# Score pass: source-block masks packed four tiles per buffer slot, one per 32-partition group, with matching `far` table, loads and lane constants

A Trainium2 kernel in raw Bass, reviewed for correctness before it was run.

## The reference

~~~python
import numpy as np
import jax
import jax.numpy as jnp
def _softmax(x, axis=-1):
    return jax.nn.softmax(x, axis=axis)
def _gelu(x):
    return jax.nn.gelu(x, approximate=True)
def _silu(x):
    return jax.nn.silu(x)
def _sigmoid(x):
    return jax.nn.sigmoid(x)
def _layernorm(x, axis=-1, eps=1e-05):
    m = jnp.mean(x, axis=axis, keepdims=True)
    v = jnp.var(x, axis=axis, keepdims=True)
    return (x - m) / jnp.sqrt(v + eps)
def _scatter_add(tgt, idx, src, axis=0):
    return tgt.at[idx].add(src)
def _segment_sum(src, seg, n):
    return jax.ops.segment_sum(src, seg, n)
kernel_name = 'mk_gnn_resnorm_d2_gnn_r32_d3fb3a'
def setup_inputs(seed: int=0):
    np.random.seed(seed)
    _w = jnp.asarray
    def _rec_inputs():
        import jax
        import jax.numpy as jnp
        _gk = jax.random.key(seed)
        x = -0.0003713 + 1 * jax.random.normal(jax.random.fold_in(_gk, 1), (3125, 128), jnp.float32)
        _s = jax.random.randint(jax.random.fold_in(_gk, 2), (50000,), 0, 3125, jnp.int32)
        _d = jax.random.randint(jax.random.fold_in(_gk, 3), (50000,), 0, 3125, jnp.int32)
        _loop = jnp.arange(3125, dtype=jnp.int32)
        src = jnp.concatenate([_s, _d, _loop])
        dst = jnp.concatenate([_d, _s, _loop])
        _o = jnp.argsort(dst, stable=True)
        src = src[_o]
        dst = dst[_o]
        edge_attr_64 = 0.000155561 + 1.00019 * jax.random.normal(jax.random.fold_in(_gk, 12), (103125, 64), jnp.float32)
        edge_weight = jax.random.uniform(jax.random.fold_in(_gk, 14), (103125,), jnp.float32, 0.0, 1)
        return (x, src, dst, edge_attr_64, edge_weight)
    x, src, dst, edge_attr_64, edge_weight = _rec_inputs()
    def _L0_gnn_setup():
        import jax, jax.numpy as jnp
        import numpy as np
        N_NODES = 3125
        D = 128
        N_EDGES = 50000
        NUM_LAYERS = 3
        key = jax.random.key(seed)
        k1, k2, k3, k4 = jax.random.split(key, 4)
        ebds = jax.random.normal(k1, (N_NODES, D), dtype=jnp.float32)
        edge_val = jax.random.uniform(k2, (N_EDGES,), dtype=jnp.float32)
        edge_row = jax.random.randint(k3, (N_EDGES,), 0, N_NODES, dtype=jnp.int32)
        edge_col = jax.random.randint(k4, (N_EDGES,), 0, N_NODES, dtype=jnp.int32)
        return {'ebds': ebds, 'edge_val': edge_val, 'edge_row': edge_row, 'edge_col': edge_col, 'num_layers': NUM_LAYERS}
    _L0_gnn_all = _L0_gnn_setup()
    _L0_gnn_in = {k: v for k, v in _L0_gnn_all.items() if k in ()}
    del _L0_gnn_all
    def _L1_gnn_setup():
        import jax, jax.numpy as jnp
        import numpy as np
        N_NODES, N_EDGES = (50000, 18750)
        NODE_DIM, EDGE_DIM = (128, 64)
        H, HD = (4, 32)
        key = jax.random.key(seed)
        k = jax.random.split(key, 6)
        node_features = jax.random.normal(k[0], (N_NODES, NODE_DIM), jnp.float32)
        edge_indices = jax.random.randint(k[1], (2, N_EDGES), 0, N_NODES, jnp.int32)
        edge_features = jax.random.normal(k[2], (N_EDGES, EDGE_DIM), jnp.float32)
        W_node = jax.random.normal(k[3], (H * HD, NODE_DIM), jnp.float32) / np.sqrt(NODE_DIM).astype(np.float32)
        W_edge = jax.random.normal(k[4], (H * HD, EDGE_DIM), jnp.float32) / np.sqrt(EDGE_DIM).astype(np.float32)
        a = jax.random.normal(k[5], (H, 3 * HD), jnp.float32)
        return {'node_features': node_features, 'edge_indices': edge_indices, 'edge_features': edge_features, 'W_node': W_node, 'W_edge': W_edge, 'a': a}
    _L1_gnn_all = _L1_gnn_setup()
    _L1_gnn_in = {k: v for k, v in _L1_gnn_all.items() if k in ('W_node', 'W_edge', 'a')}
    del _L1_gnn_all
    return {'x': x, 'src': src, 'dst': dst, 'edge_attr_64': edge_attr_64, 'edge_weight': edge_weight, 'L1_gnn_W_node': _L1_gnn_in['W_node'], 'L1_gnn_W_edge': _L1_gnn_in['W_edge'], 'L1_gnn_a': _L1_gnn_in['a']}
def reference(x, src, dst, edge_attr_64, edge_weight, L1_gnn_W_node, L1_gnn_W_edge, L1_gnn_a):
    import jax
    import jax.numpy as jnp
    def _L0_gnn_ref(ebds, edge_val, edge_row, edge_col, num_layers):
        import jax, jax.numpy as jnp
        import numpy as np
        N_NODES = 3125
        D = 128
        N_EDGES = 50000
        NUM_LAYERS = 3
        n = ebds.shape[0]
        def spmm(x):
            msgs = edge_val[:, None] * x[edge_col]
            return jax.ops.segment_sum(msgs, edge_row, num_segments=n)
        acc = ebds
        cur = ebds
        for _ in range(num_layers):
            cur = spmm(cur)
            acc = acc + cur
        return acc
    def _L1_gnn_ref(node_features, edge_indices, edge_features, W_node, W_edge, a):
        import jax, jax.numpy as jnp
        import numpy as np
        N_NODES, N_EDGES = (50000, 18750)
        NODE_DIM, EDGE_DIM = (128, 64)
        H, HD = (4, 32)
        num_nodes = node_features.shape[0]
        num_edges = edge_indices.shape[1]
        h = (node_features @ W_node.T).reshape(num_nodes, H, HD)
        e = (edge_features @ W_edge.T).reshape(num_edges, H, HD)
        src, tgt = (edge_indices[0], edge_indices[1])
        h_src = h[src]
        h_tgt = h[tgt]
        att_in = jnp.concatenate([h_src, h_tgt, e], axis=-1)
        att = jnp.sum(att_in * a, axis=-1)
        att = jnp.where(att > 0, att, 0.2 * att)
        m = jnp.maximum(jax.ops.segment_max(att, tgt, num_segments=num_nodes), 0.0)
        ex = jnp.exp(att - m[tgt])
        ones = jnp.ones((num_edges,), node_features.dtype)
        deg = jax.ops.segment_sum(ones, tgt, num_segments=num_nodes)
        denom = jax.ops.segment_sum(ex, tgt, num_segments=num_nodes) + (num_edges - deg)[:, None] * jnp.exp(-m)
        w = ex / denom[tgt]
        h_prime = jax.ops.segment_sum(w[:, :, None] * h_src, tgt, num_segments=num_nodes)
        return h_prime.reshape(num_nodes, H * HD)
    edge_index = jnp.stack([src, dst])
    x = _layernorm(x + _L0_gnn_ref(x, edge_weight, src, dst, 3), axis=-1)
    x = _layernorm(x + _L1_gnn_ref(x, edge_index, edge_attr_64, L1_gnn_W_node, L1_gnn_W_edge, L1_gnn_a), axis=-1)
    return x
_drawn_inputs = setup_inputs
def setup_inputs(seed=0):
    import zlib
    import numpy as np
    out = dict(_drawn_inputs(seed))
    spreads = {}
    factors = {}
    for name, (base, spread) in spreads.items():
        noise = np.random.default_rng([zlib.crc32(name.encode()), seed]).standard_normal(out[name].shape)
        drawn = base * np.exp(spread * noise) if base else spread * noise
        out[name] = jnp.asarray(drawn.astype(out[name].dtype))
    for name, factor in factors.items():
        out[name] = (out[name] * factor).astype(out[name].dtype)
    return out
~~~

## The kernel before

This version passed the check below.

Parts that the change does not touch are left out, as marked.

~~~python
from contextlib import ExitStack
import numpy as np
import concourse.bass as bass
from concourse import mybir
F32, BF16, F16, I32, I16 = (mybir.dt.float32, mybir.dt.bfloat16, mybir.dt.float16, mybir.dt.int32, mybir.dt.int16)
ALU, ACT = mybir.AluOpType, mybir.ActivationFunctionType
AX = mybir.AxisListType
P = 128
N, D, E, DE = 3125, 128, 103125, 64
H, HD = 4, 32
NB = -(-N // P)
NL = N - (NB - 1) * P
NP = NB * P
RS = 112
SH = 31
HE = SH * P
NH = -(-E // HE)
NG = NH // 2
SG = 2 * SH
NT = NH * SH
LP, LU = divmod(E - (NH - 1) * HE, SH)
RW = -(-E // P)
RF, RL = divmod(E, RW)
LAYERS = 3
GW = D + 2 * H
MW = D + H + 1
TBL = NP + 2 * P
EPS = 1e-5
BANK = 512
BPB = BANK // P
U = 64
HP = U // 2
W1, WR = 375, 275
assert W1 * WR == E and RF == P - 1 and RL >= U
HIP = NB + 1
REC = 6
NCH = -(-NB // 4)
PC = 5
NPC = NB // PC
RING = 6
UNITS = [(k, u, min(2, SH - u)) for k in range(2) for u in range(0, SH, 2)]
CHUNKS = [UNITS[i:i + BPB] for i in range(0, len(UNITS), BPB)]
NC = len(CHUNKS)
NE = NG * NC
EPRE = 3 * NC
EPB = 4
ER = 4
DR = 5
RR = 3
LB = 4
SETS = U // 4
UP = float(2 ** 14)
FAR = -float(2 ** 127)
GONE = 3.0e38
TPG = 5
SPH = -(-SH // TPG)
CUT = (0, 12, 24, 25)
assert NE - EPRE == EPB * 20 and NPC * PC == NB
def build(nc, x, src, dst, edge_attr, edge_weight, w_node, w_edge, att, out):
    ctx = ExitStack()
    def dram(name, shape, dt):
        return nc.dram_tensor(name, shape, dt, kind="Internal").ap()
    rec_d = dram("rec_d", (P * RW + U, REC), BF16)
    adj = dram("adj", (NB, P, HIP * P), F32)
    lh_d = dram("lh_d", (NB, P, 2 * U * 2), BF16)
    slp = dram("slp", (2, NT, P), BF16)
    z_d = dram("z_d", (E + U, H), F32)
    g_x = [dram(f"g_x{l}", (TBL, D), F32) for l in range(LAYERS + 1)]
    g_h, g_max, g_sum = dram("g_h", (TBL, GW), F32), dram("g_max", (TBL, H), F32), dram("g_sum", (TBL, MW), F32)
    with ctx:
        def sb(name, shape, dt, c=ctx):
            return c.enter_context(nc.sbuf_tensor(name, shape, dt))
        ident, ones = sb("ident", [P, P], F32), sb("ones", [P, P], F32)
        iota_lo, iota_hi = sb("iota_lo", [P, P], BF16), sb("iota_hi", [P, HIP], BF16)
        Jb, J16 = sb("Jb", [P, U], BF16), sb("J16", [P, U], F16)
        lane, dnode = sb("lane", [P, 1], F32), sb("dnode", [P, NB], F32)
        far = sb("far", [P, H, NB], BF16)
        acat, wn, we2 = sb("acat", [P, 3, H], F32), sb("wn", [P, D], F32), sb("we2", [P, 2, DE], F32)
        wext, wedge = sb("wext", [P, GW], F32), sb("wedge", [P, 2 * H], F32)
        st = sb("st", [P, 4, NB], F32)
        junk = sb("junk", [P, D], F32)
        bad, flag = sb("bad", [P, 3], F32), sb("flag", [P, 1], I32)
        off = sb("off", [P, NB], I32)
        negb = sb("negb", [P, NB, U], BF16)
        sdst = sb("sdst", [P, NB, H], F32)
        Tp, tps = sb("Tp", [P, 3, H, NB], BF16), sb("tps", [P, 2, BPB, H], F32)
        sc8 = sb("sc8", [P, 2, BPB, 2 * H], F32)
        xs, xa = sb("xs", [P, NB, D], F32), sb("xa", [P, NB, D], F32)
        mid = ExitStack()
        elog = sb("elog", [P, NT, H], F32, mid)
        with ExitStack() as early:
            ea = sb("ea", [P, 2, 2, SH, DE], F32, early)
# ... lines 93 to 108 left out
            with ExitStack() as c:
                L = [sb(f"L{i}", [P, HP, P], BF16, c) for i in range(LB)]
                Hw = [sb(f"Hw{i}", [P, 3, HP, 2, HIP], BF16, c) for i in range(2)]
                Hh = sb("Hh", [P, 2, HP, HIP], BF16, c)
                recs = sb("recs", [P, RR, U, REC], BF16, c)
                Z = sb("Z", [P, 2, 5, P], BF16, c)
                dup = sb("dup", [P, 3, 5, U, 2], BF16, c)
                rows = [sb(f"rows{i}", [P, 8, BPB, P], F32, c) for i in range(2)]
        with ExitStack() as c:
            pieces = sb("pieces", [P, RING, PC, BANK], F32, c)
            yT, x1T = sb("yT", [P, 2, BANK], F32, c), sb("x1T", [P, 2, BANK], F32, c)
            xb = sb("xb", [P, NB, D], F32, c)
            src_t = sb("src_t", [P, NT], I32, c)
            lohi_i, lohi_f = sb("lohi_i", [P, 2, NT], I32, c), sb("lohi_f", [P, 2, NT], F32, c)
            slt = sb("slt", [P, 2, 7, P], BF16, c)
            lob, hib = sb("lob", [P, 4, HE], BF16, c), sb("hib", [P, 3, HE], BF16, c)
            sel = sb("sel", [P, 2, SH, H], F32, c)
        with ExitStack() as c:
            g_w = sb("g_w", [P, NT], F32, c)
            g_back = sb("g_back", [P, LAYERS, NB, D], F32, c)
            g_x1T = sb("g_x1T", [P, P], F32, c)
            hx = sb("hx", [P, NB, GW], F32, c)
            g_src, g_dst = sb("g_src", [P, NT], I32, c), sb("g_dst", [P, NT], I32, c)
            g_ki, g_so = sb("g_ki", [P, 2], I32, c), sb("g_so", [P, 1], I32, c)
            g_key = sb("g_key", [P, 4], F32, c)
            g_trash, g_zero = sb("g_trash", [P, 1], F32, c), sb("g_zero", [P, GW], F32, c)
            g_low, g_same = sb("g_low", [P, P], F32, c), sb("g_same", [P, P], F32, c)
            g_diag, g_tmp = sb("g_diag", [P, H, P], F32, c), sb("g_tmp", [P, H, P], F32, c)
            g_a, g_b = sb("g_a", [P, GW], F32, c), sb("g_b", [P, GW], F32, c)
            g_old, g_msg, g_new = (sb(f"g_{n}", [P, GW], F32, c) for n in ("old", "msg", "new"))
            g_s = sb("g_s", [P, 4, H], F32, c)
# ... lines 140 to 144 left out
            Lq = [sb(f"Lq{i}", [P, HP, P], F16, c) for i in range(2)]
            Hq = sb("Hq", [P, 2, HP, HIP], F16, c)
            Hx = [sb(f"Hx{i}", [P, 2, HP, H, HIP], F16, c) for i in range(2)]
            lhd = sb("lhd", [P, 3, 2, U, 2], BF16, c)
            zr = sb("zr", [P, 3, U, H], F32, c)
            am = sb("am", [P, 2, H, U], F32, c)
            am2, ex = sb("am2", [P, 2, H, U], F32, c), sb("ex", [P, 2, H, U], F32, c)
            Z16 = sb("Z16", [P, 2, 2, H, P], F16, c)
            wdup = sb("wdup", [P, 2, 2 * H, U, 2], F16, c)
            mx, sm = sb("mx", [P, 2, H], F32, c), sb("sm", [P, 3, H], F32, c)
            fm, fe = sb("fm", [P, 2, 2, H], F32, c), sb("fe", [P, 2, 2, H], F32, c)
            miss = sb("miss", [P, NB], F32, c)
            scale = sb("scale", [P, NB, H], F32, c)
            oT, on = sb("oT", [P, P], F32, c), sb("on", [P, D], F32, c)
        bank = [ctx.enter_context(nc.psum_tensor(f"bank{i}", [P, BANK], F32)) for i in range(8)]
        names = """consts clears ld_f ld_d ld_s ld_w ld_wt ld_x ea0 ea1 diag_ready fb_ps fb_sb bad_sb bad_ps flag_ready
            wp1 wp2 wp3 wr1 wr2 ints rec_out rowi_ready dr0 dr1 dr2 dr3 dr4 dr_used off_ready wt_ps wt_sb
            eaT_ps eaT_sb eaT_used elog_sb
            recs0 recs1 recs2 z_dve z_act clean j_ps dup_sb dup0 dup1 dup2 lh_ready oct_ps oct_sb adj0 adj1
            ld_st ld_sc lohi_sb lohi_ps slt_sb slp_out pc0 pc1 pc2 pc3 pc4 pc5 pc_used yT_sb yt_ps xb_sb y3_sb less_ready squares
            var_ready std_ready x1_ready x1T_ps x1T_sb h_ps h_sb part_ready
            bc0 bc1 bc2 bc3 bh0 bh1 bh2 lt_ready p4_ps p4_sb  z_ready z_out z_pad pad_out
            zr0 zr1 zr2 lhd0 lhd1 lhd2 s1_sb e_sb zhi_sb zlo_sb q_ps wdup_sb hx_ready set_ps set_sb pr_ps oT_sb t_ps fin_sb y_sb outs scale_sb
            g_init g_ld g_zeroed g_x0 g_keys g_bc g_in0 g_in1 g_in2 g_in3 g_in4 g_armed g_msgs g_arg g_ex g_tot g_news g_out
            g_done g_back g_hr g_fin g_emn g_x1 g_T g_Ts g_h g_hs""".split()
        s = {n: ctx.enter_context(nc.semaphore(n)) for n in names}
        e_rows = lambda t: t[0:RF * RW].rearrange("(r w) -> r w", w=RW)
        e_rest = lambda t: t[RF * RW:E].rearrange("(r w) -> r w", r=1)
        i16 = lambda a: a.bitcast(I16).rearrange("p (n k) -> p n k", k=2)[:, :, 0]
        ANY_LAYERS = [("spmm", g_x[l], g_x[l + 1], 2) for l in range(LAYERS)]
        ANY_ATT = [("max", g_h, g_max, 3), ("sum", g_h, g_sum, 3)]
        passes = ANY_LAYERS + ANY_ATT
        def edge_tiles(eng, tiles, edges, signal):
            full = NH - 1
            split = lambda a: a.rearrange("p (h u) -> p h u", u=SH)
            eng.dma_start(split(tiles)[:, 0:full, :],
                          edges[0:full * HE].rearrange("(h p u) -> p h u", p=P, u=SH)).then_inc(signal, 16)
            last = edges[full * HE:E]
            eng.dma_start(tiles[0:LP, full * SH:NT], last[0:LP * SH].rearrange("(p u) -> p u", u=SH)).then_inc(signal, 16)
            eng.dma_start(tiles[LP:LP + 1, full * SH:full * SH + LU],
                          last[LP * SH:LP * SH + LU].rearrange("(o u) -> o u", o=1)).then_inc(signal, 16)
        def blocks_of(c):
            return range(4 * c, min(NB, 4 * c + 4))
        block = ctx.enter_context(nc.Block())
        @block.sync
        def _(sp):
            sp.wait_ge(s["clears"], 4)
            firsts = dst[0:E].rearrange("(r w) -> r w", w=W1)[:, 0:1]
            for k in range(3):
                r0, r1 = k * P, min(WR, (k + 1) * P)
                sp.dma_start(fcol[0:r1 - r0, k:k + 1], firsts[r0:r1, :], allow_slow_non_contiguous=True).then_inc(s["ld_f"], 16)
            def load_rows(a, t, n):
                sp.dma_start(a[0:RS, 0:RW], e_rows(t)[0:RS, :]).then_inc(s[n], 16)
                sp.dma_start(a[RS:RF, 0:RW], e_rows(t)[RS:RF, :]).then_inc(s[n], 16)
                sp.dma_start(a[RF:RF + 1, 0:RL], e_rest(t)).then_inc(s[n], 16)
            load_rows(dst_h, dst, "ld_d")
            sp.dma_start(dst_h[0:RS, RW:RW + U], e_rows(dst)[1:RS + 1, 0:U]).then_inc(s["ld_d"], 16)
            sp.dma_start(dst_h[RS:RF - 1, RW:RW + U], e_rows(dst)[RS + 1:RF, 0:U]).then_inc(s["ld_d"], 16)
            sp.dma_start(dst_h[RF - 1:RF, RW:RW + U], e_rest(dst)[:, 0:U]).then_inc(s["ld_d"], 16)
            load_rows(w_r, edge_weight, "ld_w")
            load_rows(src_r, src, "ld_s")
            for h in range(H):
                sp.dma_start(acat[h * HD:(h + 1) * HD, :, h], att[h, :].rearrange("(k d) -> d k", k=3),
                             allow_slow_non_contiguous=True).then_inc(s["ld_wt"], 16)
            sp.dma_start(wn[:, :], w_node).then_inc(s["ld_wt"], 16)
            for k in range(2):
                sp.dma_start(we2[:, k, :], w_edge).then_inc(s["ld_wt"], 16)
            def load_attr(g):
                buf, last = g % 2, g == NG - 1
# ... lines 214 to 217 left out
                if last:
                    rest = edge_attr[(NH - 1) * HE:E, :]
                    sp.dma_start(ea[0:LP, buf, 1, :, :].rearrange("p u d -> p (u d)"),
                                 rest[0:LP * SH, :].rearrange("(p u) d -> p (u d)", u=SH)).then_inc(s[f"ea{buf}"], 16)
                    sp.dma_start(ea[LP:LP + 1, buf, 1, 0:LU, :].rearrange("p u d -> p (u d)"),
                                 rest[LP * SH:LP * SH + LU, :].rearrange("(o u) d -> o (u d)", o=1)).then_inc(s[f"ea{buf}"], 16)
            load_attr(0)
            load_attr(1)
            sp.wait_ge(s["consts"], 4)
            sp.dma_start(xs[:, 0:NB - 1, :], x[0:(NB - 1) * P, :].rearrange("(b p) d -> p b d", p=P)).then_inc(s["ld_x"], 16)
            for r0, r1 in ((0, 48), (48, NL)):
                sp.dma_start(xs[r0:r1, NB - 1, :], x[(NB - 1) * P + r0:(NB - 1) * P + r1, :]).then_inc(s["ld_x"], 16)
            sp.dma_start(rec_d[P * RW:P * RW + U, :].rearrange("(o u) f -> o (u f)", o=1), zrec[0:1, :]).then_inc(s["rec_out"], 16)
            sp.wait_ge(s["wp3"], 1)
# ... lines 232 to 250 left out
                    sp.wait_ge(s["oct_sb"], 8 * (j + 1))
                    for c in range(2):
                        for d in range(2):
                            r0 = c * U + d * HIP
                            d0 = d * U + c * HP
                            sp.dma_start(adj[j, d0:d0 + HP, :].rearrange("d (i n) -> i d n", n=P),
                                         rows[j % 2][r0:r0 + HIP, :, :, :].rearrange("i o v n -> i (o v) n")).then_inc(s[f"adj{j % 2}"], 16)
            def load_piece(n):
                c, q = n // NPC % NCH, n % NPC
                if n >= RING:
                    sp.wait_ge(s["pc_used"], n - RING + 1)
                w = len(blocks_of(c)) * P
                sp.dma_start(pieces[:, n % RING, :, 0:w], adj[q * PC:(q + 1) * PC, :, c * BANK:c * BANK + w].rearrange("j p n -> p j n"))\
                    .then_inc(s[f"pc{n % RING}"], 16)
            def load_half(h):
                b, d = h % 4, h % 3
                if h >= 4:
                    sp.wait_ge(s["p4_ps"], (h - 3) * SPH)
                sp.dma_start(lob[:, b, :], slp[0, h * SH:(h + 1) * SH, :].rearrange("(o t) e -> o (t e)", o=1)
                             .broadcast_to([P, HE])).then_inc(s[f"bc{b}"], 16)
                if h >= 3:
                    sp.wait_ge(s["p4_ps"], (h - 2) * SPH)
                sp.dma_start(hib[:, d, :], slp[1, h * SH:(h + 1) * SH, :].rearrange("(o t) e -> o (t e)", o=1)
                             .broadcast_to([P, HE])).then_inc(s[f"bh{d}"], 16)
            def layers():
                sp.wait_ge(s["elog_sb"], NG)
                sp.wait_ge(s["adj0"], 64 * (NB - NB // 2))
                sp.wait_ge(s["adj1"], 64 * (NB // 2))
                for k in range(3):
                    sp.wait_ge(s[f"dup{k}"], 16 * len(range(k, NB, 3)))
                for n in range(RING):
                    load_piece(n)
                sp.wait_ge(s["ld_sc"], 1)
                edge_tiles(sp, src_t[:, :], src, s["ld_st"])
                for n in range(RING, RING + 5):
                    load_piece(n)
                sp.wait_ge(s["slt_sb"], 14)
                for k in range(2):
                    for q in range(7):
                        r = min(P, NT - q * P)
                        sp.dma_start(slp[k, q * P:q * P + r, :], slt[0:r, k, q, :]).then_inc(s["slp_out"], 16)
                for n in range(RING + 5, LAYERS * NCH * NPC - 12):
                    load_piece(n)
# ... lines 294 to 298 left out
            def store_half(h):
                sp.wait_ge(s["z_ready"], h + 1)
                a = elog[:, h * SH:(h + 1) * SH, :]
                n = P if h < NH - 1 else LP
                sp.dma_start(z_d[h * HE:h * HE + n * SH, :].rearrange("(p u) f -> p (u f)", u=SH),
                             a[0:n, :, :].rearrange("p u f -> p (u f)")).then_inc(s["z_out"], 16)
                if h == NH - 1:
                    sp.dma_start(z_d[E - LU:E, :].rearrange("(o u) f -> o (u f)", o=1),
                                 a[LP:LP + 1, 0:LU, :].rearrange("p u f -> p (u f)")).then_inc(s["z_out"], 16)
            def scores():
                sp.wait_ge(s["z_pad"], 1)
                sp.dma_start(z_d[E:E + U, :].rearrange("(o u) f -> o (u f)", o=1),
                             sel[0:1, 0:2, :, :].rearrange("p k u h -> p (k u h)")[:, 0:U * 2].rearrange("p (o n) -> p o n", o=1)
                             .broadcast_to([1, 2, U * 2])).then_inc(s["pad_out"], 16)
                for h in range(NH):
                    if h + 3 < NH:
                        load_half(h + 3)
                    store_half(h)
            def attention():
                for j in range(NB):
                    if j >= 3:
                        sp.wait_ge(s["hx_ready"], 2 * (j - 2))
                    else:
                        sp.wait_ge(s["z_out"], 16 * (NH + 1))
                    sp.dma_start(lhd[:, j % 3, :, :, :].rearrange("p q u k -> p (q u k)"), lh_d[j, :, :]).then_inc(s[f"lhd{j % 3}"], 16)
                for k in range(3):
# ... lines 325 to 331 left out
            def any_path():
# ... lines 333 to 341 left out
                for t in g_x + [g_h, g_max, g_sum]:
                    w = t.shape[1]
                    sp.dma_start(t.rearrange("(p r) w -> p r w", p=P), g_zero[:, 0:w].rearrange("p (o w) -> p o w", o=1)
                                 .broadcast_to([P, TBL // P, w])).then_inc(s["g_zeroed"], 16)
                sp.wait_ge(s["g_zeroed"], 16 * (LAYERS + 4))
                sp.wait_ge(s["ld_x"], 48)
                sp.dma_start(g_x[0][0:NP, :].rearrange("(b p) d -> p b d", p=P), xs[:, :, :]).then_inc(s["g_x0"], 16)
                sp.wait_ge(s["g_done"], LAYERS * NT + 1)
                for l in range(LAYERS):
                    sp.dma_start(g_back[:, l, :, :], g_x[l + 1][0:NP, :].rearrange("(b p) d -> p b d", p=P)).then_inc(s["g_back"], 16)
                sp.wait_ge(s["g_hs"], NB)
                sp.dma_start(g_h[0:NP, :].rearrange("(b p) d -> p b d", p=P), hx[:, :, :]).then_inc(s["g_hr"], 16)
                sp.wait_ge(s["g_done"], len(passes) * NT + 1)
                sp.wait_ge(s["g_hr"], 16)
                sp.dma_start(g_num[:, :, :], g_sum[0:NP, :].rearrange("(b p) d -> p b d", p=P)).then_inc(s["g_fin"], 16)
# ... lines 357 to 360 left out
                sp.wait_ge(s["outs"], 32)
            sp.wait_ge(s["flag_ready"], 1)
            plain = sp.value_load(flag[0:1, 0:1], min_val=0, max_val=1)
            with sp.If(plain):
# ... lines 365 to 368 left out
            with sp.Else():
                any_path()
        @block.gpsimd
        def _(pool):
            pool.iota(dst_h[:, :], pattern=[[1, RW + U]], base=4000, channel_multiplier=0).then_inc(s["clears"], 1)
            pool.memset(fcol[:, :], 5000).then_inc(s["clears"], 1)
            pool.memset(acat[:, :, :], 0.0).then_inc(s["clears"], 1)
            pool.memset(w_r[:, :], 0.0)
            pool.memset(src_r[:, :], 0).then_inc(s["clears"], 1)
            c = s["consts"]
            pool.memset(ident[:, :], 0.0).then_inc(c, 1)
            pool.memset(ones[:, :], 1.0).then_inc(c, 1)
            pool.memset(xs[:, NB - 1, :], 0.0).then_inc(c, 1)
            pool.memset(zrec[:, :], 0.0).then_inc(c, 1)
            pool.memset(Jb[:, :], 0.0).then_inc(c, 1)
            pool.memset(far[:, :, :], FAR).then_inc(c, 1)
            pool.wait_ge(c, 6)
            pool.affine_select(out=ident[:, :], in_=ident[:, :], compare_op=ALU.not_equal, fill=1.0, base=0,
                               pattern=[[-1, P]], channel_multiplier=1).then_inc(c, 1)
            pool.iota(dnode[:, :], pattern=[[P, NB]], base=0, channel_multiplier=1,
                      allow_small_or_imprecise_dtypes=True).then_inc(c, 1)
            pool.iota(lane[:, :], pattern=[[0, 1]], base=0, channel_multiplier=1,
                      allow_small_or_imprecise_dtypes=True).then_inc(c, 1)
            pool.iota(iota_lo[:, :], pattern=[[1, P]], base=0, channel_multiplier=0,
                      allow_small_or_imprecise_dtypes=True).then_inc(c, 1)
            pool.iota(iota_hi[:, :], pattern=[[1, HIP]], base=0, channel_multiplier=0,
                      allow_small_or_imprecise_dtypes=True).then_inc(c, 1)
            turned = Jb[:, :].rearrange("p (o c v) -> p o c v", c=2, v=BPB)
            steps = [[-BPB, 8], [-HP, 2], [-1, BPB]]
            pool.affine_select(out=turned, in_=turned, compare_op=ALU.not_equal, fill=1.0, base=0,
                               pattern=steps, channel_multiplier=1).then_inc(c, 1)
            pool.affine_select(out=far[:, :, :], in_=far[:, :, :], compare_op=ALU.not_equal, fill=0.0, base=0,
                               pattern=[[0, H], [-1, NB]], channel_multiplier=1).then_inc(c, 1)
            pool.wait_ge(c, 13)
            pool.affine_select(out=turned, in_=turned, compare_op=ALU.not_equal, fill=1.0, base=-U,
                               pattern=steps, channel_multiplier=1).then_inc(c, 1)
            pool.wait_ge(c, 14)
            pool.tensor_copy(J16[:, :], Jb[:, :]).then_inc(c, 1)
            pool.wait_ge(s["rowi_ready"], 1)
            rows = dst.rearrange("(r w) -> r w", w=W1)
            for j in range(NB):
                if j >= DR:
                    pool.wait_ge(s["dr_used"], j - DR + 1)
                pool.indirect_dma_start(out=drow[:, j % DR, :], out_offset=None, in_=rows,
                                        in_offset=bass.IndirectOffsetOnAxis(ap=rowi[:, j:j + 1], axis=0)).then_inc(s[f"dr{j % DR}"], 16)
            def adjacency():
                pool.wait_ge(s["off_ready"], 1)
                pool.wait_ge(s["rec_out"], 32)
# ... lines 417 to 423 left out
            def attention():
                pool.wait_ge(s["z_out"], 16 * (NH + 1))
                for j in range(NB):
                    if j >= 3:
# ... lines 428 to 431 left out
            def any_tiles(k):
                kind, table, result, gathers = passes[k]
                n0 = k * NT
                with pool.Fori(0, NT) as t:
# ... lines 436 to 449 left out
                    pool.indirect_dma_start(out=result, out_offset=bass.IndirectOffsetOnAxis(ap=g_so[:, 0:1], axis=0),
                                            in_=g_new[:, 0:result.shape[1]], in_offset=None).then_inc(s["g_out"], 16)
                    pool.wait_ge(s["g_out"], t * 16 + (n0 + 1) * 16)
                    pool.sem_inc(s["g_done"], 1)
            def any_path():
# ... lines 455 to 466 left out
                pool.affine_select(out=g_low[:, :], in_=g_low[:, :], compare_op=ALU.is_ge, fill=0.0, base=-1,
                                   pattern=[[-1, P]], channel_multiplier=1).then_inc(g, 1)
                pool.sem_inc(s["g_done"], 1)
                pool.wait_ge(s["g_x0"], 16)
# ... lines 471 to 473 left out
                for k in range(LAYERS, len(passes)):
                    any_tiles(k)
            pool.wait_ge(s["flag_ready"], 1)
            plain = pool.value_load(flag[0:1, 0:1], min_val=0, max_val=1)
            with pool.If(plain):
# ... lines 479 to 483 left out
        def _(pe):
            pe.wait_ge(s["consts"], 15)
            pe.wait_ge(s["ld_wt"], 16 * (H + 3))
            pe.transpose(bank[0][:, 0:D], wn[:, :], ident[:, :])
            pe.matmul(bank[1][:, 0:2 * H], wn[:, :], acat[:, 0:2, :].rearrange("p k h -> p (k h)"), start=True, stop=True)
            pe.matmul(bank[2][:, 0:H], we2[:, :, :].rearrange("p k d -> p (k d)"), acat[:, 2, :],
                      start=True, stop=True).then_inc(s["wt_ps"], 1)
            pe.wait_ge(s["diag_ready"], 1)
            pe.matmul(bank[3][:, 0:3 * P], ones[:, :], diag[:, :, :].rearrange("p k n -> p (k n)"), start=True, stop=True)\
                .then_inc(s["fb_ps"], 1)
            pe.wait_ge(s["bad_sb"], 1)
            pe.matmul(bank[4][:, 0:1], ones[:, :], bad[:, 2:3], start=True, stop=True).then_inc(s["bad_ps"], 1)
            pe.wait_ge(s["wt_sb"], 1)
            def logits(q):
# ... lines 498 to 587 left out
            def layers():
                for l in range(LAYERS):
                    cur = (xs, xa, xb)[l]
                    for c in range(NCH):
# ... lines 592 to 595 left out
                        for q in range(NPC):
                            i = n * NPC + q
                            if n == 0 and q == 0:
                                pe.wait_ge(s["ld_x"], 48)
                                pe.wait_ge(s["oct_sb"], 8 * NB)
                            if l and c == 0 and q == 0:
# ... lines 602 to 629 left out
                        pe.transpose(bank[4 + n % 4][0:r, 0:P], lohi_f[:, k, q * P:q * P + r], ident[:, :]).then_inc(s["lohi_ps"], 1)
            def scores():
                pe.wait_ge(s["part_ready"], NCH)
                pe.wait_ge(s["h_sb"], NCH)
                i = 0
                for h in range(NH):
                    pe.wait_ge(s["lt_ready"], h + 1)
                    for t0 in range(0, SH, TPG):
                        if i >= 6:
                            pe.wait_ge(s["p4_sb"], i - 5)
                        for t in range(t0, min(SH, t0 + TPG)):
                            o = bank[i % 6][:, (t - t0) * H * NB:(t - t0 + 1) * H * NB]
                            for k in range(3):
                                pe.matmul(o, lob[:, h % 4, t * P:(t + 1) * P], Tp[:, k, :, :].rearrange("p h i -> p (h i)"),
                                          start=(k == 0), stop=False)
                            m = pe.matmul(o, hib[:, h % 3, t * P:(t + 1) * P], far[:, :, :].rearrange("p h i -> p (h i)"),
                                          start=False, stop=True)
                        m.then_inc(s["p4_ps"], 1)
                        i += 1
            def turn_weights(j):
                pe.wait_ge(s["zhi_sb"], j + 1)
                pe.wait_ge(s["zlo_sb"], j + 1)
                if j >= 1:
                    pe.wait_ge(s["wdup_sb"], j)
                if j >= 3:
                    pe.wait_ge(s["fin_sb"], j - 2)
                for q in range(2 * H):
                    m = pe.matmul(bank[6][:, q * U:(q + 1) * U], Z16[:, j % 2, q // H, q % H, :], J16[:, :], start=True, stop=True)
                m.then_inc(s["q_ps"], 1)
            def weights_set(j, q):
                n, i = 2 * j + q // 8, 16 * j + q
# ... lines 661 to 689 left out
            def attention():
                pe.wait_ge(s["p4_sb"], NH * SPH)
                turn_weights(0)
                for j in range(NB + 2):
# ... lines 694 to 715 left out
            def any_path():
# ... lines 717 to 729 left out
                for k in range(LAYERS, len(passes)):
                    any_tiles(k)
            pe.wait_ge(s["flag_ready"], 1)
            plain = pe.value_load(flag[0:1, 0:1], min_val=0, max_val=1)
            with pe.If(plain):
# ... lines 735 to 741 left out
        def _(act):
# ... lines 743 to 750 left out
            act.nop().then_inc(s["wt_sb"], 1)
            act.wait_ge(s["ld_w"], 48)
            act.copy(rec[:, :, 2], w_r[:, :]).then_inc(s["wp1"], 1)
            act.wait_ge(s["fb_ps"], 1)
            act.copy(fbs[:, :], bank[3][:, 0:WR]).then_inc(s["fb_sb"], 1)
            act.wait_ge(s["wr1"], 1)
            act.copy(rec[:, :, 3], wt[:, 0, :]).then_inc(s["wp2"], 1)
# ... lines 758 to 943 left out
            def any_path():
# ... lines 945 to 961 left out
                act.activation(st[:, 2, :], st[:, 1, :], ACT.Sqrt).then_inc(s["std_ready"], 1)
            act.wait_ge(s["flag_ready"], 1)
            plain = act.value_load(flag[0:1, 0:1], min_val=0, max_val=1)
            with act.If(plain):
# ... lines 966 to 971 left out
        def _(dve):
            dve.wait_ge(s["consts"], 15)
            dve.wait_ge(s["ld_f"], 48)
            dve.tensor_copy(fcf[:, :], fcol[:, :])
            dve.drain()
            for k in range(3):
                m = dve.tensor_scalar(diag[:, k, :], ident[:, :], fcf[:, k:k + 1], None, ALU.mult)
            m.then_inc(s["diag_ready"], 1)
            dve.wait_ge(s["ld_d"], 96)
            d16 = i16(dst_h[:, :])
            dve.scalar_tensor_tensor(out=pj[:, 0, :], in0=d16[:, 1:RW + 1], scalar=1.0, in1=d16[:, 0:RW], op0=ALU.mult,
# ... lines 983 to 986 left out
            dve.drain()
            dve.tensor_tensor(bad[:, 2:3], bad[:, 0:1], bad[:, 1:2], ALU.add).then_inc(s["bad_sb"], 1)
            dve.wait_ge(s["wp1"], 1)
            dve.tensor_tensor(wt[:, 0, :], w_r[:, :], rec[:, :, 2], ALU.subtract).then_inc(s["wr1"], 1)
            dve.wait_ge(s["ld_s"], 48)
            dve.tensor_single_scalar(ti[:, 0, :], src_r[:, :], P - 1, op=ALU.bitwise_and)
            dve.tensor_single_scalar(ti[:, 1, :], src_r[:, :], 7, op=ALU.arith_shift_right)
# ... lines 994 to 997 left out
            dve.tensor_tensor(wt[:, 1, :], wt[:, 0, :], rec[:, :, 3], ALU.subtract).then_inc(s["wr2"], 1)
            dve.wait_ge(s["fb_sb"], 1)
            for j in range(NB):
                dve.tensor_scalar(pj[:, j % 2, 0:WR], fbs[:, :], dnode[:, j:j + 1], 0.0, ALU.is_lt, ALU.add, accum_out=nrow[:, j:j + 1])
# ... lines 1002 to 1004 left out
            dve.tensor_copy(rowi[:, :], rowf[:, :]).then_inc(s["rowi_ready"], 1)
            dve.wait_ge(s["bad_ps"], 1)
            dve.tensor_scalar(flag[:, :], bank[4][:, 0:1], 0.0, None, ALU.is_equal)
            dve.drain()
# ... lines 1009 to 1061 left out
                dve.memset(Z[:, :, :, :], 0.0)
                for i in range(2):
                    dve.memset(bank[i][:, :], 0.0)
                dve.drain()
                dve.sem_inc(s["clean"], 1)
                mask_records(0)
                mask_records(1)
                for j in range(NB):
                    if j + 2 < NB:
                        mask_records(j + 2)
                    one_hots(2 * j)
                    one_hots(2 * j + 1)
            def sources():
                dve.wait_ge(s["adj0"], 64 * (NB - NB // 2))
                dve.wait_ge(s["adj1"], 64 * (NB // 2))
                dve.memset(src_t[:, (NH - 1) * SH:NT], 0).then_inc(s["ld_sc"], 1)
                dve.wait_ge(s["ld_st"], 48)
                dve.tensor_single_scalar(lohi_i[:, 0, :], src_t[:, :], P - 1, op=ALU.bitwise_and)
                dve.tensor_single_scalar(lohi_i[:, 1, :], src_t[:, :], 7, op=ALU.arith_shift_right)
                dve.drain()
                dve.tensor_copy(lohi_f[:, :, :], lohi_i[:, :, :]).then_inc(s["lohi_sb"], 1)
            def lanes(h):
                dve.wait_ge(s[f"bc{h % 4}"], 16 * (h // 4 + 1))
                dve.tensor_scalar(lob[:, h % 4, :], lob[:, h % 4, :], lane[:, 0:1], None, ALU.is_equal)
                dve.wait_ge(s[f"bh{h % 3}"], 16 * (h // 3 + 1))
                dve.tensor_scalar(hib[:, h % 3, :], hib[:, h % 3, :], lane[:, 0:1], None, ALU.is_equal)\
                    .then_inc(s["lt_ready"], 1)
            def layers():
                sources()
                dve.wait_ge(s["xb_sb"], NCH)
                for b in range(NB):
                    dve.scalar_tensor_tensor(out=xs[:, b, :], in0=xs[:, b, :], scalar=2.0, in1=xa[:, b, :], op0=ALU.mult, op1=ALU.add)
                dve.drain()
                for c in range(NCH):
                    dve.wait_ge(s["xb_sb"], NCH + c + 1)
                    for b in blocks_of(c):
                        dve.tensor_tensor(xs[:, b, :], xs[:, b, :], xb[:, b, :], ALU.add)
                dve.drain()
                for c in range(NCH):
                    bs = blocks_of(c)
                    less, var, std, inv = (st[:, k, bs[0]:bs[-1] + 1] for k in range(4))
# ... lines 1103 to 1107 left out
                    dve.drain()
                    dve.tensor_scalar(less, less, -1.0 / D, None, ALU.mult).then_inc(s["less_ready"], 1)
                    dve.wait_ge(s["squares"], c + 1)
                    dve.tensor_scalar(var, var, 1.0 / D, EPS, ALU.mult, ALU.add).then_inc(s["var_ready"], 1)
# ... lines 1112 to 1141 left out
            def scores():
# ... lines 1143 to 1146 left out
                for h in range(NH):
                    if h + 2 < NH:
                        lanes(h + 2)
                    if h < 2:
                        dve.wait_ge(s["pad_out"], 16)
                    for t0 in range(0, SH, TPG):
                        n = min(SH, t0 + TPG) - t0
                        dve.wait_ge(s["p4_ps"], i + 1)
                        dve.tensor_reduce(sel[:, h % 2, t0:t0 + n, :], bank[i % 6][:, 0:n * H * NB].rearrange("p (t h i) -> p t h i", t=n, h=H),
                                          AX.X, ALU.max).then_inc(s["p4_sb"], 1)
                        i += 1
                    dve.drain()
                    dve.tensor_tensor(elog[:, h * SH:(h + 1) * SH, :], elog[:, h * SH:(h + 1) * SH, :], sel[:, h % 2, :, :], ALU.add)\
                        .then_inc(s["z_ready"], 1)
            def logits_of(j):
                v = j % 2
# ... lines 1163 to 1404 left out
INPUTS = ["x", "src", "dst", "edge_attr_64", "edge_weight", "L1_gnn_W_node", "L1_gnn_W_edge", "L1_gnn_a"]
def kernel(**inputs):
# ... lines 1407 to 1410 left out
    for name in INPUTS:
        a = np.ascontiguousarray(inputs[name])
        arrays[f"in_{name}"] = a
        args.append(nc.dram_tensor(f"in_{name}", a.shape, mybir.dt.from_np(a.dtype), kind="ExternalInput").ap())
    out = nc.dram_tensor("out", (N, D), F32, kind="ExternalOutput").ap()
# ... lines 1416 to 1419 left out
~~~

## The change

Only 25 source blocks exist, so broadcasting a tile's block number to all 128 partitions wastes most of the mask. The change packs four tiles into one slot of `hib`, tile `t` using partitions `32*(t%4)` onward of slot `t//4`. It compares them with the lane number modulo 32 and multiplies by a `far` variant that is zero outside that partition group. This cuts the broadcast traffic of `hib` and its mask work on the Vector engine about fourfold. It also frees enough SBUF for `hib` to have four buffers, like `lob`.

~~~diff
--- before.py
+++ after.py
@@ -53,8 +53,9 @@
 FAR = -float(2 ** 127)
 GONE = 3.0e38
 TPG = 5
 SPH = -(-SH // TPG)
+TG = -(-SH // 4)
 CUT = (0, 12, 24, 25)
 assert NE - EPRE == EPB * 20 and NPC * PC == NB
 def build(nc, x, src, dst, edge_attr, edge_weight, w_node, w_edge, att, out):
     ctx = ExitStack()
@@ -73,9 +74,10 @@
         ident, ones = sb("ident", [P, P], F32), sb("ones", [P, P], F32)
         iota_lo, iota_hi = sb("iota_lo", [P, P], BF16), sb("iota_hi", [P, HIP], BF16)
         Jb, J16 = sb("Jb", [P, U], BF16), sb("J16", [P, U], F16)
         lane, dnode = sb("lane", [P, 1], F32), sb("dnode", [P, NB], F32)
-        far = sb("far", [P, H, NB], BF16)
+        far = sb("far", [P, 4, H, NB], BF16)
+        lane_h, lane_i = sb("lane_h", [P, 1], F32), sb("lane_i", [P, 2], I32)
         acat, wn, we2 = sb("acat", [P, 3, H], F32), sb("wn", [P, D], F32), sb("we2", [P, 2, DE], F32)
         wext, wedge = sb("wext", [P, GW], F32), sb("wedge", [P, 2 * H], F32)
         st = sb("st", [P, 4, NB], F32)
         junk = sb("junk", [P, D], F32)
@@ -120,9 +122,9 @@
             xb = sb("xb", [P, NB, D], F32, c)
             src_t = sb("src_t", [P, NT], I32, c)
             lohi_i, lohi_f = sb("lohi_i", [P, 2, NT], I32, c), sb("lohi_f", [P, 2, NT], F32, c)
             slt = sb("slt", [P, 2, 7, P], BF16, c)
-            lob, hib = sb("lob", [P, 4, HE], BF16, c), sb("hib", [P, 3, HE], BF16, c)
+            lob, hib = sb("lob", [P, 4, HE], BF16, c), sb("hib", [P, 4, TG, P], BF16, c)
             sel = sb("sel", [P, 2, SH, H], F32, c)
         with ExitStack() as c:
             g_w = sb("g_w", [P, NT], F32, c)
             g_back = sb("g_back", [P, LAYERS, NB, D], F32, c)
@@ -156,15 +158,15 @@
             miss = sb("miss", [P, NB], F32, c)
             scale = sb("scale", [P, NB, H], F32, c)
             oT, on = sb("oT", [P, P], F32, c), sb("on", [P, D], F32, c)
         bank = [ctx.enter_context(nc.psum_tensor(f"bank{i}", [P, BANK], F32)) for i in range(8)]
-        names = """consts clears ld_f ld_d ld_s ld_w ld_wt ld_x ea0 ea1 diag_ready fb_ps fb_sb bad_sb bad_ps flag_ready
+        names = """lane_set consts clears ld_f ld_d ld_s ld_w ld_wt ld_x ea0 ea1 diag_ready fb_ps fb_sb bad_sb bad_ps flag_ready
             wp1 wp2 wp3 wr1 wr2 ints rec_out rowi_ready dr0 dr1 dr2 dr3 dr4 dr_used off_ready wt_ps wt_sb
             eaT_ps eaT_sb eaT_used elog_sb
             recs0 recs1 recs2 z_dve z_act clean j_ps dup_sb dup0 dup1 dup2 lh_ready oct_ps oct_sb adj0 adj1
             ld_st ld_sc lohi_sb lohi_ps slt_sb slp_out pc0 pc1 pc2 pc3 pc4 pc5 pc_used yT_sb yt_ps xb_sb y3_sb less_ready squares
             var_ready std_ready x1_ready x1T_ps x1T_sb h_ps h_sb part_ready
-            bc0 bc1 bc2 bc3 bh0 bh1 bh2 lt_ready p4_ps p4_sb  z_ready z_out z_pad pad_out
+            bc0 bc1 bc2 bc3 bh0 bh1 bh2 bh3 lt_ready p4_ps p4_sb  z_ready z_out z_pad pad_out
             zr0 zr1 zr2 lhd0 lhd1 lhd2 s1_sb e_sb zhi_sb zlo_sb q_ps wdup_sb hx_ready set_ps set_sb pr_ps oT_sb t_ps fin_sb y_sb outs scale_sb
             g_init g_ld g_zeroed g_x0 g_keys g_bc g_in0 g_in1 g_in2 g_in3 g_in4 g_armed g_msgs g_arg g_ex g_tot g_news g_out
             g_done g_back g_hr g_fin g_emn g_x1 g_T g_Ts g_h g_hs""".split()
         s = {n: ctx.enter_context(nc.semaphore(n)) for n in names}
@@ -262,17 +264,17 @@
                 w = len(blocks_of(c)) * P
                 sp.dma_start(pieces[:, n % RING, :, 0:w], adj[q * PC:(q + 1) * PC, :, c * BANK:c * BANK + w].rearrange("j p n -> p j n"))\
                     .then_inc(s[f"pc{n % RING}"], 16)
             def load_half(h):
-                b, d = h % 4, h % 3
+                b = h % 4
                 if h >= 4:
                     sp.wait_ge(s["p4_ps"], (h - 3) * SPH)
                 sp.dma_start(lob[:, b, :], slp[0, h * SH:(h + 1) * SH, :].rearrange("(o t) e -> o (t e)", o=1)
                              .broadcast_to([P, HE])).then_inc(s[f"bc{b}"], 16)
-                if h >= 3:
-                    sp.wait_ge(s["p4_ps"], (h - 2) * SPH)
-                sp.dma_start(hib[:, d, :], slp[1, h * SH:(h + 1) * SH, :].rearrange("(o t) e -> o (t e)", o=1)
-                             .broadcast_to([P, HE])).then_inc(s[f"bh{d}"], 16)
+                for v in range(4):
+                    n = len(range(v, SH, 4))
+                    sp.dma_start(hib[32 * v:32 * v + 32, b, 0:n, :], slp[1, h * SH + v:h * SH + v + 4 * n - 3:4, :]
+                                 .rearrange("(o t) e -> o t e", o=1).broadcast_to([32, n, P])).then_inc(s[f"bh{b}"], 16)
             def layers():
                 sp.wait_ge(s["elog_sb"], NG)
                 sp.wait_ge(s["adj0"], 64 * (NB - NB // 2))
                 sp.wait_ge(s["adj1"], 64 * (NB // 2))
@@ -380,9 +382,12 @@
             pool.memset(ones[:, :], 1.0).then_inc(c, 1)
             pool.memset(xs[:, NB - 1, :], 0.0).then_inc(c, 1)
             pool.memset(zrec[:, :], 0.0).then_inc(c, 1)
             pool.memset(Jb[:, :], 0.0).then_inc(c, 1)
-            pool.memset(far[:, :, :], FAR).then_inc(c, 1)
+            pool.memset(far[:, :, :, :], 0.0)
+            for v in range(4):
+                m = pool.memset(far[32 * v:32 * v + 32, v, :, :], FAR)
+            m.then_inc(c, 1)
             pool.wait_ge(c, 6)
             pool.affine_select(out=ident[:, :], in_=ident[:, :], compare_op=ALU.not_equal, fill=1.0, base=0,
                                pattern=[[-1, P]], channel_multiplier=1).then_inc(c, 1)
             pool.iota(dnode[:, :], pattern=[[P, NB]], base=0, channel_multiplier=1,
@@ -396,10 +401,14 @@
             turned = Jb[:, :].rearrange("p (o c v) -> p o c v", c=2, v=BPB)
             steps = [[-BPB, 8], [-HP, 2], [-1, BPB]]
             pool.affine_select(out=turned, in_=turned, compare_op=ALU.not_equal, fill=1.0, base=0,
                                pattern=steps, channel_multiplier=1).then_inc(c, 1)
-            pool.affine_select(out=far[:, :, :], in_=far[:, :, :], compare_op=ALU.not_equal, fill=0.0, base=0,
-                               pattern=[[0, H], [-1, NB]], channel_multiplier=1).then_inc(c, 1)
+            for v in range(4):
+                a = far[32 * v:32 * v + 32, v, :, :]
+                m = pool.affine_select(out=a, in_=a, compare_op=ALU.not_equal, fill=0.0, base=0,
+                                       pattern=[[0, H], [-1, NB]], channel_multiplier=1)
+            m.then_inc(c, 1)
+            pool.iota(lane_i[:, 0:1], pattern=[[0, 1]], base=0, channel_multiplier=1).then_inc(s["lane_set"], 1)
             pool.wait_ge(c, 13)
             pool.affine_select(out=turned, in_=turned, compare_op=ALU.not_equal, fill=1.0, base=-U,
                                pattern=steps, channel_multiplier=1).then_inc(c, 1)
             pool.wait_ge(c, 14)
@@ -641,9 +650,9 @@
                             o = bank[i % 6][:, (t - t0) * H * NB:(t - t0 + 1) * H * NB]
                             for k in range(3):
                                 pe.matmul(o, lob[:, h % 4, t * P:(t + 1) * P], Tp[:, k, :, :].rearrange("p h i -> p (h i)"),
                                           start=(k == 0), stop=False)
-                            m = pe.matmul(o, hib[:, h % 3, t * P:(t + 1) * P], far[:, :, :].rearrange("p h i -> p (h i)"),
+                            m = pe.matmul(o, hib[:, h % 4, t // 4, :], far[:, t % 4, :, :].rearrange("p h i -> p (h i)"),
                                           start=False, stop=True)
                         m.then_inc(s["p4_ps"], 1)
                         i += 1
             def turn_weights(j):
@@ -1073,19 +1082,26 @@
                     one_hots(2 * j + 1)
             def sources():
                 dve.wait_ge(s["adj0"], 64 * (NB - NB // 2))
                 dve.wait_ge(s["adj1"], 64 * (NB // 2))
-                dve.memset(src_t[:, (NH - 1) * SH:NT], 0).then_inc(s["ld_sc"], 1)
+                dve.memset(hib[:, :, :, :], 0.0)
+                dve.wait_ge(s["lane_set"], 1)
+                dve.tensor_single_scalar(lane_i[:, 1:2], lane_i[:, 0:1], 31, op=ALU.bitwise_and)
+                dve.drain()
+                dve.tensor_copy(lane_h[:, :], lane_i[:, 1:2])
+                dve.memset(src_t[:, (NH - 1) * SH:NT], 0)
+                dve.drain()
+                dve.sem_inc(s["ld_sc"], 1)
                 dve.wait_ge(s["ld_st"], 48)
                 dve.tensor_single_scalar(lohi_i[:, 0, :], src_t[:, :], P - 1, op=ALU.bitwise_and)
                 dve.tensor_single_scalar(lohi_i[:, 1, :], src_t[:, :], 7, op=ALU.arith_shift_right)
                 dve.drain()
                 dve.tensor_copy(lohi_f[:, :, :], lohi_i[:, :, :]).then_inc(s["lohi_sb"], 1)
             def lanes(h):
                 dve.wait_ge(s[f"bc{h % 4}"], 16 * (h // 4 + 1))
                 dve.tensor_scalar(lob[:, h % 4, :], lob[:, h % 4, :], lane[:, 0:1], None, ALU.is_equal)
-                dve.wait_ge(s[f"bh{h % 3}"], 16 * (h // 3 + 1))
-                dve.tensor_scalar(hib[:, h % 3, :], hib[:, h % 3, :], lane[:, 0:1], None, ALU.is_equal)\
+                dve.wait_ge(s[f"bh{h % 4}"], 64 * (h // 4 + 1))
+                dve.tensor_scalar(hib[:, h % 4, :, :], hib[:, h % 4, :, :], lane_h[:, 0:1], None, ALU.is_equal)\
                     .then_inc(s["lt_ready"], 1)
             def layers():
                 sources()
                 dve.wait_ge(s["xb_sb"], NCH)
~~~

## The check

The check is the build for the chip, then a run in the instruction-level simulator with its race detector on. The run must end, and the outputs must be finite and agree with the reference within bounds. The ways it can end:

A. it passes
B. a data race: two accesses to the same memory (SBUF, PSUM or DRAM) that nothing orders, a PSUM bank conflict among them
C. a semaphore race: a wait that different increments can meet, or an increment or clear that is not ordered with a wait and can change what the wait sees
D. deadlock or hang: instructions wait on each other for ever, whether the build finds the cycle, the simulator stops, or the run times out
E. NaN or inf turns up in an output or on the way
F. wrong values: finite, but they differ from the reference by more than the check allows
G. a read of memory that was never written or still holds another tile's data, or an access out of bounds
H. the build refuses the kernel: no space, an operand or instruction that the hardware rules do not allow, or a check of the builder such as low-precision accumulation
I. the chip stops the program with an error

## The review, before the run

**`far` on Pool.** `pool.memset(far[:, :, :, :], 0.0)` has no increment and is followed directly by four FAR memsets on partition slices, the last of which increments `consts`. The total is unchanged: 6 after the memsets, 13 after the `far` selects, 15 after `J16`. The waits 6, 13, 14 and 15 therefore still hold. Completion of the unsignalled instructions is inferred from a later one on the same engine. The old code already relied on that with `pool.memset(w_r[:, :], 0.0)` ahead of the signalled `src_r` memset.

The zero and FAR memsets are a same-engine write after write with no wait. Per the Trainium skill's "GPSIMD Engine Reference", core k owns partitions 16k to 16k+15, so each byte is written twice by one core in order. The DVE loop over `pj[:, j % 2, 0:WR]` shows no drain between rewrites, though three lines there are hidden. The selects that read `far` come after `pool.wait_ge(c, 6)`.

**Partition index in `affine_select`.** This place deserves the least trust. The slice `far[32 * v:32 * v + 32, v, :, :]` uses `base=0` for every `v`. That is right only if the channel index counts from the operand's first partition. If it were absolute, groups 1 to 3 would have no zero at `i == p - 32v`, and three quarters of the tiles would score about -2^127. The operand describes a 32-channel instruction, so the relative reading is the natural one. No visible line proves it.

**Lane constant.** `lane_i` is an integer iota signalled by `lane_set`, which Pool issues without depending on DVE. DVE waits, ANDs with 31, drains, copies to fp32 `lane_h`, and drains again before `lanes` reads it.

**Indices.** For `SH = 31` the counts `n` are 8, 8, 8 and 7. Row `h*SH+v+4s` goes to slot s of group v, which matches `t // 4` and `t % 4`. The largest slice stop, at h=25 and v=2, is 775+2+32-3 = 806 = NT, so it is in bounds. Shapes `[32, n, P]` agree on both sides, and runs are 256 contiguous bytes.

**Uninitialised bytes.** Slot 7 of partitions 96–127 is never loaded. `dve.memset(hib[:, :, :, :], 0.0)` fills it. Repeated `is_equal` leaves 0 or 1 there, and `far[96:128, 0..2]` is zero, so the product is zero and no NaN arises.

**Ordering of that memset.** It runs after the full `adj0`/`adj1` waits. By the visible sizes `hib` lies near byte 182,000, where earlier storage is most likely `rows`, whose readers those waits cover. DMA writes into `hib` follow `sp.wait_ge(s["ld_sc"], 1)`. `ld_sc` is now incremented after a drain, as `clean` already is.

**Reuse of `hib`.** It has four buffers. `load_half(h)` waits for `p4_ps` at `(h - 3) * SPH`, which is all seven groups of half h-4. That covers `lob` and `hib` alike, so the dropped `(h - 2)` wait is not needed. DVE writes in place only after all four DMAs of that half.

**Semaphores.** Four DMAs of 16 give 64 per half, and the wait is `64 * (h // 4 + 1)`. The next round on that semaphore is issued only after PE has consumed the current one. Waiting for the full total is what the skill page "DMA: Bandwidth & Descriptors" requires. The list holds 146 names.

**Deadlock.** `load_half(h+3)` waits for half h-1, already implied by the preceding `store_half(h-1)`. The load of half 3 now has no such wait, so the change only relaxes.

**Matmul and numerics.** The operands are `[128,128]` and `[128,100]`. Bank use is still 500 of 512 columns. Partitions outside the group multiply a 0/1 mask by zero, so sums match the old ones. Block numbers up to 24 and lanes up to 31 are exact in bf16.

**Space.** `hib` shrinks from 23,808 to 8,192 bytes per partition. The permanent area grows by about 612 bytes, and only hidden buffers could make that matter.

Chances: A 0.71, B 0.07, C 0.01, D 0.02, E 0.01, F 0.09, G 0.02, H 0.06, I 0.01.

Forecast: A

## The result

The version failed with a data race.

~~~text
RaceCondition: Single-core race (core 0)
WRITE(far) without proper synchronization with prior op WRITE(far) which is Pool instruction #16, but this WRITE is only synchronized with Pool instructions through #4.
Prior Instruction I-877 :  PL Memset out=[dt.bfloat16@far_set:[[400, 128], [1, 400]]] mode=Const constant=0 
Current Instruction I-878 :  PL Memset out=[dt.bfloat16@far_set:[[400, 32], [1, 100]]] mode=Const constant=65280 
~~~

## The repair

A later version passed the same check. Against the failing version:

~~~diff
--- before.py
+++ after.py
@@ -377,48 +377,46 @@
             pool.memset(acat[:, :, :], 0.0).then_inc(s["clears"], 1)
             pool.memset(w_r[:, :], 0.0)
             pool.memset(src_r[:, :], 0).then_inc(s["clears"], 1)
             c = s["consts"]
             pool.memset(ident[:, :], 0.0).then_inc(c, 1)
             pool.memset(ones[:, :], 1.0).then_inc(c, 1)
             pool.memset(xs[:, NB - 1, :], 0.0).then_inc(c, 1)
             pool.memset(zrec[:, :], 0.0).then_inc(c, 1)
             pool.memset(Jb[:, :], 0.0).then_inc(c, 1)
-            pool.memset(far[:, :, :, :], 0.0)
-            for v in range(4):
-                m = pool.memset(far[32 * v:32 * v + 32, v, :, :], FAR)
-            m.then_inc(c, 1)
+            pool.memset(far[:, :, :, :], FAR).then_inc(c, 1)
             pool.wait_ge(c, 6)
             pool.affine_select(out=ident[:, :], in_=ident[:, :], compare_op=ALU.not_equal, fill=1.0, base=0,
                                pattern=[[-1, P]], channel_multiplier=1).then_inc(c, 1)
             pool.iota(dnode[:, :], pattern=[[P, NB]], base=0, channel_multiplier=1,
                       allow_small_or_imprecise_dtypes=True).then_inc(c, 1)
             pool.iota(lane[:, :], pattern=[[0, 1]], base=0, channel_multiplier=1,
                       allow_small_or_imprecise_dtypes=True).then_inc(c, 1)
             pool.iota(iota_lo[:, :], pattern=[[1, P]], base=0, channel_multiplier=0,
                       allow_small_or_imprecise_dtypes=True).then_inc(c, 1)
             pool.iota(iota_hi[:, :], pattern=[[1, HIP]], base=0, channel_multiplier=0,
                       allow_small_or_imprecise_dtypes=True).then_inc(c, 1)
             turned = Jb[:, :].rearrange("p (o c v) -> p o c v", c=2, v=BPB)
             steps = [[-BPB, 8], [-HP, 2], [-1, BPB]]
             pool.affine_select(out=turned, in_=turned, compare_op=ALU.not_equal, fill=1.0, base=0,
                                pattern=steps, channel_multiplier=1).then_inc(c, 1)
-            for v in range(4):
-                a = far[32 * v:32 * v + 32, v, :, :]
-                m = pool.affine_select(out=a, in_=a, compare_op=ALU.not_equal, fill=0.0, base=0,
-                                       pattern=[[0, H], [-1, NB]], channel_multiplier=1)
-            m.then_inc(c, 1)
+            pool.affine_select(out=far[:, :, :, :], in_=far[:, :, :, :], compare_op=ALU.not_equal, fill=0.0, base=0,
+                               pattern=[[-32, 4], [0, H], [-1, NB]], channel_multiplier=1).then_inc(c, 1)
             pool.iota(lane_i[:, 0:1], pattern=[[0, 1]], base=0, channel_multiplier=1).then_inc(s["lane_set"], 1)
             pool.wait_ge(c, 13)
             pool.affine_select(out=turned, in_=turned, compare_op=ALU.not_equal, fill=1.0, base=-U,
                                pattern=steps, channel_multiplier=1).then_inc(c, 1)
             pool.wait_ge(c, 14)
             pool.tensor_copy(J16[:, :], Jb[:, :]).then_inc(c, 1)
+            for base, sign in ((0, 1), (31, -1)):
+                pool.wait_ge(s["lane_set"], 1 + (sign < 0))
+                pool.affine_select(out=far[:, :, :, :], in_=far[:, :, :, :], compare_op=ALU.is_ge, fill=0.0, base=base,
+                                   pattern=[[-32 * sign, 4], [0, H], [0, NB]], channel_multiplier=sign).then_inc(s["lane_set"], 1)
             pool.wait_ge(s["rowi_ready"], 1)
             rows = dst.rearrange("(r w) -> r w", w=W1)
             for j in range(NB):
                 if j >= DR:
                     pool.wait_ge(s["dr_used"], j - DR + 1)
                 pool.indirect_dma_start(out=drow[:, j % DR, :], out_offset=None, in_=rows,
                                         in_offset=bass.IndirectOffsetOnAxis(ap=rowi[:, j:j + 1], axis=0)).then_inc(s[f"dr{j % DR}"], 16)
             def adjacency():
                 pool.wait_ge(s["off_ready"], 1)
@@ -1078,19 +1076,19 @@
                 for j in range(NB):
                     if j + 2 < NB:
                         mask_records(j + 2)
                     one_hots(2 * j)
                     one_hots(2 * j + 1)
             def sources():
                 dve.wait_ge(s["adj0"], 64 * (NB - NB // 2))
                 dve.wait_ge(s["adj1"], 64 * (NB // 2))
                 dve.memset(hib[:, :, :, :], 0.0)
-                dve.wait_ge(s["lane_set"], 1)
+                dve.wait_ge(s["lane_set"], 3)
                 dve.tensor_single_scalar(lane_i[:, 1:2], lane_i[:, 0:1], 31, op=ALU.bitwise_and)
                 dve.drain()
                 dve.tensor_copy(lane_h[:, :], lane_i[:, 1:2])
                 dve.memset(src_t[:, (NH - 1) * SH:NT], 0)
                 dve.drain()
                 dve.sem_inc(s["ld_sc"], 1)
                 dve.wait_ge(s["ld_st"], 48)
                 dve.tensor_single_scalar(lohi_i[:, 0, :], src_t[:, :], P - 1, op=ALU.bitwise_and)
                 dve.tensor_single_scalar(lohi_i[:, 1, :], src_t[:, :], 7, op=ALU.arith_shift_right)
~~~

## Which parts matter

Each of these was run through the same check:

- only the part of the repair at lines 386 to 389 (from `pool.memset(far[:, :, :, :], 0.0)`) of the failing version: failed with a data race ("RaceCondition: Serialization hazard (Pool instruction with Q7 core 2 reading SBUF partitions 32-47 then Pool instruction with Q7 core 0 reading SBUF partitions 32-47): the earlier instruction is Pool instruction #22 and engine Pool is only synchronized with Pool instructions through #16 when the current instruction issues; two Q7 cores both reading, or both writing, the same 16 SBUF partitions at the same time can corrupt data and hang the Pool engine (seen on trn2 hardware). Make the Pool engine wait for the earlier instruction's completion before it is")
- the repair without its part at lines 405 to 409 (from `for v in range(4):`) of the failing version: failed with a data race ("RaceCondition: Serialization hazard (Pool instruction with Q7 core 2 reading SBUF partitions 32-47 then Pool instruction with Q7 core 0 reading SBUF partitions 32-47): the earlier instruction is Pool instruction #22 and engine Pool is only synchronized with Pool instructions through #16 when the current instruction issues; two Q7 cores both reading, or both writing, the same 16 SBUF partitions at the same time can corrupt data and hang the Pool engine (seen on trn2 hardware). Make the Pool engine wait for the earlier instruction's completion before it is")
- the repair without its part at lines 416 to 416 (from `pool.wait_ge(s["rowi_ready"], 1)`) of the failing version: deadlocked ("DeadlockException: Deadlock detected! / simulate(): machine quiescent with 53 timeline(s) still parked — deadlock: /   core 0 I-1128: parked on SemWait { wait: SyncWait { sync_type: semaphore, id: 193, ant_name: Some("z_out"), wait_mode: sem_ge_imm, wait_value: Some(432), wait_reg: None }, receive_overhead_ns: 8 }")
- the repair without its part at lines 1087 to 1087 (from `dve.wait_ge(s["lane_set"], 1)`) of the failing version: failed with a data race ("RaceCondition: Single-core race (core 0) / READ(far) without proper synchronization with prior op WRITE(far) which is Pool instruction #28, but this READ is only synchronized with Pool instructions through #27. / Prior Instruction I-900 :  PL TensorScalarAffineSelect wait:S[lane_set]>=2 out=[dt.bfloat16@far_set:[[400, 128], [1, 400]]] in=[R[Pool_zero], dt.bfloat16@far_set:[[400, 128], [1, 400]]] base=31 pattern=[[32, 4], [0, 4], [0, 25]] channel_multiplier=-1 compare_op=AluOpType.is_ge fill_value=nan  update:S[lane_set]++1")
- only the part of the repair at lines 405 to 409 (from `for v in range(4):`) of the failing version: failed with a data race, as before
- only the part of the repair at lines 416 to 416 (from `pool.wait_ge(s["rowi_ready"], 1)`) of the failing version: failed with a data race, as before

## Why

**The fault.** The change replaced one signalled `far` memset with five writes, four of which overwrite parts of the first:

- `pool.memset(far[:, :, :, :], 0.0)` has no increment.
- `m = pool.memset(far[32 * v:32 * v + 32, v, :, :], FAR)` runs four times straight after it, with no wait in between.

Each FAR write covers bytes that the zero write has just covered. The first own wait that Pool makes in the visible code is `pool.wait_ge(c, 6)`, which comes after all five.

**How the message comes about.** The zero memset is Pool instruction #16, with `constant=0` on `[[400, 128], [1, 400]]`. The next instruction, I-878, writes `[[400, 32], [1, 100]]`, which is one 32-partition slice. Pool has observed its own completions only through #4, so nothing the checker accepts orders the second write after the first. Issue order on Pool is not enough. By the adjacent instruction numbers this is the first trip, v = 0.

**A second fault behind it.** With only the memset part of the repair, the run fails on a serialization hazard against Pool instruction #22, with Pool synchronized through #16. Counting from `far` as #16:

- the `ident` select is #17;
- the iotas of `dnode`, `lane`, `iota_lo` and `iota_hi` are #18 to #21;
- the first `turned` select is #22.

The later message about #28, with `base=31`, agrees with this count. So #22 is a full-width select in which Q7 core 2 reads partitions 32-47 of `Jb`. By its partitions, the instruction it clashes with is the v = 1 slice select on `far[32:64, 1, :, :]`, whose partitions 32-47 are read by core 0. The tensors differ; the shared partitions are what matter. An instruction that starts at partition 32 therefore gave those partitions to core 0. The FAR memsets for v = 1 to 3 start above partition 0 too and may carry the same hazard as writes. No run isolates that.

**What the repair does.**

- Lines 386 to 389 become one full-width FAR memset with an increment. This removes the reported write after write.
- Lines 405 to 409 become one full-width select with `[-32, 4]` in its pattern. This removes the slice reads. Leaving this part out still fails with the serialization hazard, so the new memset does not suffice without it. The repair without the memset part was not run.
- The two `is_ge` selects after `J16` put the zeros back outside each group, a job the zero memset used to do. Each waits on `lane_set` before touching `far`.
- The DVE wait rises from 1 to 3, so that readers of `far` come after both selects. Without this part, the run reports READ(far) against #28.

Leaving out the two selects but keeping the wait at 3 deadlocks. The only increment left on `lane_set` is the `lane_i` iota, so the count stops at 1. DVE stops in `sources()` before `dve.sem_inc(s["ld_sc"], 1)`, and SP's `layers()` waits on `ld_sc` before it loads the source ids. The printed wait, `z_out` at 432 = 16 * (NH + 1), is one of 53 stuck timelines and lies downstream of this.

Either of the first two select parts alone (lines 405 to 409, or line 416) still fails with a data race. The parts at lines 416 and 1087 complete the new construction of `far`; the first of them alone does not cure the data race, and the second was not run alone. This is a cure and does not merely silence the check: every rewrite of `far` is now full-width and follows a wait that covers the write before it.

**Not settled.** No run shows whether the slice selects would have given right values, since whether their channel index counts from the slice start was never reached. Keeping the slices and adding waits between them was not run. The packed `hib`, its loads and its semaphores are untouched by the repair, apart from the raised `lane_set` wait next to its memset, and they pass in the repaired version.

## On a chip

Probably harmful: the tool message for the slice selects says that two Q7 cores both reading, or both writing, the same 16 partitions at the same time can corrupt data and hang the Pool engine, "seen on trn2 hardware", and the Trainium skill's "GPSIMD Engine Reference" says that consecutive Pool instructions do not hold the cores in step. If the slice memsets map to cores as the slice reads do, a late zero from another core could overwrite FAR in groups 1 to 3. For the exact pair reported, the slice at partition 0, no harm on a chip is shown.

## The review in hindsight

The review found the place and closed it wrongly. It wrote "The zero and FAR memsets are a same-engine write after write with no wait", then dismissed it because "core k owns partitions 16k to 16k+15, so each byte is written twice by one core in order". That assumed the mapping holds for an instruction that starts at partition 32, and that one core's program order satisfies the checker. The first message denies the second assumption, and the part runs deny the first.

Its precedent for the overwrite did not fit. The `w_r` and `src_r` memsets were cited for another point, that a later increment covers an earlier unsignalled instruction; that point was right, but it says nothing about two writes to the same bytes. The `pj` loop is on DVE, and the review itself noted that lines there are hidden.

The Pool code gave the better precedent. `pool.wait_ge(c, 6)` stands before the selects on `ident`, `Jb` and `far`, `pool.wait_ge(c, 13)` before the second `turned` select, and `pool.wait_ge(c, 14)` before the copy of `Jb`. Every visible reuse in `consts` had a wait, and the new pair did not.

The slice selects were doubted only for their channel index, not for which core would serve them. The semaphore totals and the reuse of `hib` were checked soundly.

## What to carry to other kernels

When one Pool write becomes a fill followed by patches, treat each overlap as a dependency that needs a wait or an explicit drain, even though the engine is the same. Pool instructions that start at a partition other than 0 may be served by other Q7 cores than a full-width instruction uses on those partitions, so mixing the two without a wait can be a hazard even on different tensors. Full-width instructions with the group index in the pattern avoid that mismatch of cores, but overlapping writes among them still need waits or explicit drains; when they add increments, recount the value that every reader waits for.
